# A change to a kernel

A Trainium2 kernel in Tile. Each change is traced through the code before it is run; then its result is given, and at the end why.

## The inputs

From the reference program:

~~~python
kernel_name = 'mk_sandwich_d1_jaxref_r2_46a774'
_drawn_inputs = setup_inputs
def setup_inputs(seed: int=0):
    np.random.seed(seed)
    _w = jnp.asarray
    def _L0_attn_setup():
        import jax, jax.numpy as jnp
        import numpy as np
        from jax import lax
        B, T, D, H = (4, 2048, 512, 16)
        d = D // H
        key = jax.random.key(seed)
        k0, k1, k2, k3, k4 = jax.random.split(key, 5)
        s = 1.0 / np.sqrt(D)
        x = jax.random.normal(k0, (B, T, D), dtype=jnp.float32)
        Wv = jax.random.normal(k1, (D, D), dtype=jnp.float32) * s
        Wo = jax.random.normal(k2, (D, D), dtype=jnp.float32) * s
        Wg = jax.random.normal(k3, (H, D), dtype=jnp.float32) * s
        Wb = jax.random.normal(k4, (H, D), dtype=jnp.float32) * s
        return {'x': x, 'Wv': Wv, 'Wo': Wo, 'Wg': Wg, 'Wb': Wb}
    _L0_attn_in = _L0_attn_setup()
    def _L0_ffn_setup():
        import jax, jax.numpy as jnp
        import numpy as np
        LN_EPS = 0.001
        EPS = 1e-05
        QB = 128.0
        def ste_round(x):
            return x + jax.lax.stop_gradient(jnp.round(x) - x)
        key = jax.random.key(seed)
        k1, k2 = jax.random.split(key)
        x = jax.random.normal(k1, (4, 4096, 512), dtype=jnp.float32)
        weight = jax.random.normal(k2, (512, 512), dtype=jnp.float32) * 0.02
        ln_gamma = jnp.ones((512,), dtype=jnp.float32)
        ln_beta = jnp.zeros((512,), dtype=jnp.float32)
        return {'x': x, 'weight': weight, 'ln_gamma': ln_gamma, 'ln_beta': ln_beta}
    _L0_ffn_in = _L0_ffn_setup()
    _d = {'L0_attn_x': _L0_attn_in['x'], 'L0_attn_Wv': _L0_attn_in['Wv'], 'L0_attn_Wo': _L0_attn_in['Wo'], 'L0_attn_Wg': _L0_attn_in['Wg'], 'L0_attn_Wb': _L0_attn_in['Wb'], 'L0_ffn_weight': _L0_ffn_in['weight'], 'L0_ffn_ln_gamma': _L0_ffn_in['ln_gamma'], 'L0_ffn_ln_beta': _L0_ffn_in['ln_beta']}
    _x0 = _d['L0_attn_x']
    _d['L0_attn_x'] = jax.random.normal(jax.random.fold_in(jax.random.key(seed), 1), (4, 4096, 512), dtype=_x0.dtype)
    del _x0
    return _d
def setup_inputs(seed=0):
    import zlib
    import numpy as np
    out = dict(_drawn_inputs(seed))
    spreads = {'L0_ffn_ln_gamma': (1.0, 0.2), 'L0_ffn_ln_beta': (0.0, 0.1)}
    factors = {}
    for name, (base, spread) in spreads.items():
        noise = np.random.default_rng([zlib.crc32(name.encode()), seed]).standard_normal(out[name].shape)
        drawn = base * np.exp(spread * noise) if base else spread * noise
        out[name] = jnp.asarray(drawn.astype(out[name].dtype))
    for name, factor in factors.items():
        out[name] = (out[name] * factor).astype(out[name].dtype)
    return out
~~~

## The kernel

This version passes the check below.

~~~python
from contextlib import ExitStack
import concourse.bass as bass
import concourse.tile as tile
from concourse import bass_isa, mybir
from concourse.masks import make_identity
from concourse._compat import with_exitstack
F32 = mybir.dt.float32
AF = mybir.ActivationFunctionType
ALU = mybir.AluOpType
AX = mybir.AxisListType
P = 128
LN_EPS_OUTER = 1e-5
LN_EPS_FFN = 1e-3
EPS = 1e-5
QB = 128.0
ROUND = 12582912.0
@with_exitstack
def kernel_body(
    ctx: ExitStack,
    tc: tile.TileContext,
    x: bass.AP,
    wv: bass.AP,
    wo: bass.AP,
    wg: bass.AP,
    wb: bass.AP,
    wf: bass.AP,
    ln_g: bass.AP,
    ln_b: bass.AP,
    out: bass.AP,
):
    nc = tc.nc
    B, T, D = x.shape
    H = wg.shape[0]
    DH = D // H
    KC = D // P
    NCH = T // P
    NT = B * NCH
    HQ = P // DH
    NQ = H // HQ
    assert D == 512 and DH == 32 and T % P == 0
    const = ctx.enter_context(tc.tile_pool(name="const", bufs=1))
    dram = ctx.enter_context(tc.tile_pool(name="dram", bufs=1, space=bass.MemoryType.DRAM))
    psum = ctx.enter_context(tc.tile_pool(name="psum", bufs=8, space=bass.MemoryType.PSUM))
    x1_d = dram.tile([NT, P, D], F32, name="x1_d")
    xn_d = dram.tile([NT, P, D], F32, name="xn_d")
    def bank(name):
        return psum.tile([P, 512], F32, tag="bank", name=name)
    ident = const.tile([P, P], F32, name="ident")
    make_identity(nc, ident)
    mhalf = const.tile([P, H], F32, name="mhalf")
    nc.gpsimd.memset(mhalf, -0.5)
    gmax = const.tile([P, NT], F32, name="gmax")
    lng = const.tile([P, KC], F32, name="lng")
    lnb = const.tile([P, KC], F32, name="lnb")
    with nc.allow_non_contiguous_dma(reason="two short vectors, once"):
        nc.sync.dma_start(out=lng, in_=ln_g.rearrange("(k p) -> p k", p=P))
        nc.sync.dma_start(out=lnb, in_=ln_b.rearrange("(k p) -> p k", p=P))
    def bcast(ap, shape, axis):
        return ap.unsqueeze(axis).to_broadcast(shape)
    def rstd_of(pool, var, eps, name):
        t = pool.tile([P, 1], F32, tag="vpe", name=f"vpe_{name}")
        nc.gpsimd.tensor_scalar_add(t, var, eps)
        r = pool.tile([P, 1], F32, tag="rstd", name=f"rstd_{name}")
        nc.gpsimd.tensor_tensor(r, t, mhalf[:, 0:1], ALU.pow)
        return r
    def mean_var(pool, src, name):
        st = pool.tile([P, 6], F32, tag="st", name=f"st_{name}")
        nc.vector.bn_stats(st, src)
        mv = pool.tile([P, 2], F32, tag="mv", name=f"mv_{name}")
        nc.vector.bn_aggr(mv, st)
        return mv
    with ExitStack() as ph1:
        once = ph1.enter_context(tc.tile_pool(name="once", bufs=1))
        wk = ph1.enter_context(tc.tile_pool(name="wk", bufs=2))
        stat = ph1.enter_context(tc.tile_pool(name="stat", bufs=8))
        upper = once.tile([P, P], F32, name="upper")
        nc.gpsimd.memset(upper, 1.0)
        nc.gpsimd.affine_select(
            out=upper, in_=upper, compare_op=ALU.is_gt, fill=0.0,
            base=0, pattern=[[1, P]], channel_multiplier=-1,
        )
        idc = once.tile([P, DH], F32, name="idc")
        nc.vector.tensor_reduce(idc, ident.rearrange("p (c s) -> p s c", s=DH), AX.X, ALU.add)
        levels = [1, 2, 4, 8, 16]
        lmask = {}
        for k in levels:
            full = wk.tile([P, P], F32, tag="sq", name=f"full_{k}")
            nc.gpsimd.memset(full, 0.0)
            left = full.rearrange("p (i j k) -> p i j k", j=2, k=k)[:, :, 0, :]
            nb_ = P // (2 * k)
            nc.gpsimd.memset(left, 1.0)
            nc.gpsimd.affine_select(
                out=left, in_=left, compare_op=ALU.is_ge, fill=0.0,
                base=-k, pattern=[[-2 * k, nb_], [0, k]], channel_multiplier=1,
            )
            nc.gpsimd.affine_select(
                out=left, in_=left, compare_op=ALU.is_ge, fill=0.0,
                base=2 * k - 1, pattern=[[2 * k, nb_], [0, k]], channel_multiplier=-1,
            )
            lmask[k] = once.tile([P, DH], F32, name=f"lmask_{k}")
            nc.vector.tensor_reduce(
                lmask[k], full.rearrange("p (c s) -> p s c", s=DH), AX.X, ALU.add
            )
        def transposed(w, name):
            raw = once.tile([P, KC, D], F32, tag="wraw", name=f"raw_{name}")
            nc.sync.dma_start(out=raw, in_=w.rearrange("(o p) i -> p o i", p=P))
            wt = once.tile([P, KC, D], F32, name=f"wt_{name}")
            for k in range(KC):
                ps = bank(f"ps_{name}_{k}")
                for o in range(KC):
                    nc.tensor.transpose(
                        ps[:, o * P : (o + 1) * P], raw[:, o, k * P : (k + 1) * P], ident
                    )
                nc.scalar.copy(wt[:, k, :], ps)
            return wt
        wvT = transposed(wv, "wv")
        woT = transposed(wo, "wo")
        wgbT = once.tile([P, 2, KC, H], F32, name="wgbT")
        for i, w in enumerate((wg, wb)):
            raw = once.tile([H, D], F32, tag=f"wgraw{i}", name=f"raw_g{i}")
            nc.sync.dma_start(out=raw, in_=w)
            ps = bank(f"ps_g{i}")
            for k in range(KC):
                nc.tensor.transpose(
                    ps[:, k * H : (k + 1) * H], raw[:, k * P : (k + 1) * P], ident[:H, :H]
                )
            nc.scalar.copy(wgbT[:, i, :, :].rearrange("p k h -> p (k h)"), ps[:, : KC * H])
        state = []
        for b in range(B):
            s_ = once.tile([P, NQ, P], F32, name=f"state_{b}")
            nc.vector.memset(s_, 0.0)
            state.append(s_)
        nat_bd, q_bd = [], []
        for i in range(2):
            t = once.tile([P, H, P], F32, name=f"nat_bd_{i}")
            nc.vector.memset(t, 0.0)
            nat_bd.append(t)
            t = once.tile([P, H, P], F32, name=f"q_bd_{i}")
            nc.vector.memset(t, 0.0)
            q_bd.append(t)
        n_bd = {"q": 0}
        units = [(b, c) for c in range(NCH) for b in range(B)]
        cx = [dict() for _ in units]
        def prep(u):
            b, c = units[u]
            n = f"{b}_{c}"
            xt = wk.tile([P, D], F32, tag="x", name=f"x_{n}", bufs=9)
            nc.sync.dma_start(out=xt, in_=x[b, c * P : (c + 1) * P, :])
            cx[u]["x"] = xt
            mv = mean_var(stat, xt, f"a{n}")
            rs = rstd_of(stat, mv[:, 1:2], LN_EPS_OUTER, f"a{n}")
            yield
            h = wk.tile([P, D], F32, tag="r", name=f"h_{n}", bufs=8)
            nc.vector.tensor_scalar(h, xt, mv[:, 0:1], rs, ALU.subtract, ALU.mult)
            sq = wk.tile([P, D], F32, tag="sq", name=f"sq_{n}")
            nc.scalar.activation(sq, h, AF.Square)
            ss = stat.tile([P, H], F32, tag="ss", name=f"ss_{n}")
            nc.vector.tensor_reduce(ss, sq.rearrange("p (h d) -> p h d", h=H), AX.X, ALU.add)
            yield
            ps = bank(f"ps_hT_{n}")
            for k in range(KC):
                nc.tensor.transpose(ps[:, k * P : (k + 1) * P], h[:, k * P : (k + 1) * P], ident)
            hT = wk.tile([P, KC, P + 1], F32, tag="hT", name=f"hT_{n}", bufs=6)
            nc.scalar.copy(hT[:, :, 0:P], ps.rearrange("p (k t) -> p k t", k=KC))
            cx[u]["hT"] = hT
            if c > 0:
                nc.gpsimd.tensor_copy(cx[u - B]["hT"][:, :, P : P + 1], hT[:, :, 0:1])
            if c == NCH - 1:
                nc.gpsimd.memset(hT[:, :, P : P + 1], 0.0)
            cx[u]["prepped"] = True
            yield
            nc.vector.tensor_scalar_max(ss, ss, 1e-24)
            rn = stat.tile([P, H], F32, tag="rn", name=f"rn_{n}")
            nc.gpsimd.tensor_tensor(rn, ss, mhalf, ALU.pow)
            h3 = h.rearrange("p (h d) -> p h d", h=H)
            nc.gpsimd.tensor_tensor(h3, h3, bcast(rn, [P, H, DH], 2), ALU.mult)
            cx[u]["r"] = h
        def inv_a(u):
            b, c = units[u]
            n = f"{b}_{c}"
            my = cx[u]
            r = my["r"]
            ps = bank(f"ps_rT_{n}")
            for q in range(NQ):
                nc.tensor.transpose(ps[:, q * P : (q + 1) * P], r[:, q * P : (q + 1) * P], ident)
            rT = wk.tile([P, NQ, P], F32, tag="rT", name=f"rT_{n}", bufs=4)
            nc.scalar.copy(rT.rearrange("p q t -> p (q t)"), ps)
            my["rT"] = rT
            yield
            at = wk.tile([P, H, P], F32, tag="at", name=f"at_{n}", bufs=3)
            my["at"] = at
            at_by = at.rearrange("p (q j) t -> p j q t", j=HQ)
            for j in range(HQ):
                ps = bank(f"ps_gram_{n}_{j}")
                rows = slice(j * DH, (j + 1) * DH)
                for q in range(NQ):
                    nc.tensor.matmul(
                        ps[:, q * P : (q + 1) * P], lhsT=rT[rows, q, :], rhs=rT[rows, q, :],
                        start=True, stop=True,
                    )
                nc.vector.tensor_tensor(
                    at_by[:, j, :, :], ps.rearrange("p (q t) -> p q t", q=NQ),
                    bcast(upper, [P, NQ, P], 1), ALU.mult,
                )
                if j % 2:
                    yield
            while u + B < NT and not cx[u + B].get("prepped"):
                yield
            hT = my["hT"]
            ps = bank(f"ps_v_{n}")
            for k in range(KC):
                nc.tensor.matmul(
                    ps, lhsT=hT[:, k, 1 : P + 1], rhs=wvT[:, k, :],
                    start=(k == 0), stop=(k == KC - 1),
                )
            v = wk.tile([P, D], F32, tag="v", name=f"v_{n}", bufs=3)
            nc.scalar.copy(v, ps)
            my["v"] = v
            ps = bank(f"ps_gb_{n}")
            for i in range(2):
                for k in range(KC):
                    nc.tensor.matmul(
                        ps[:, i * H : (i + 1) * H], lhsT=hT[:, k, i : P + i],
                        rhs=wgbT[:, i, k, :], start=(k == 0), stop=(k == KC - 1),
                    )
            gb = stat.tile([P, 2, H], F32, tag="gb", name=f"gb_{n}")
            nc.scalar.activation(gb.rearrange("p i h -> p (i h)"), ps[:, : 2 * H], AF.Sigmoid)
            my["gate"], my["beta"] = gb[:, 0, :], gb[:, 1, :]
            nbeta = stat.tile([P, H], F32, tag="nbeta", name=f"nbeta_{n}")
            nc.scalar.mul(nbeta, gb[:, 1, :], -1.0)
            nat = nat_bd[u % 2]
            for i in range(P // DH):
                s = slice(i * DH, (i + 1) * DH)
                nc.gpsimd.tensor_tensor(
                    nat[s, :, s], at[s, :, s], bcast(nbeta[s, :], [DH, H, DH], 2), ALU.mult
                )
            yield
            yield from level(u, 1)
            yield from level(u, 2)
        def inv_b(u):
            for k in (4, 8, 16):
                yield from level(u, k)
        def level(u, k):
            b, c = units[u]
            n = f"{b}_{c}_{k}"
            my = cx[u]
            nat = nat_bd[u % 2]
            ps = bank(f"ps_x_{n}")
            for h in range(H):
                nc.tensor.matmul(
                    ps[:, h * DH : (h + 1) * DH], lhsT=nat[:, h, :],
                    rhs=idc if k == 1 else my["p"][:, h, :], start=True, stop=True,
                )
            xm = wk.tile([P, H, DH], F32, tag="xm", name=f"xm_{n}")
            nc.vector.tensor_tensor(
                xm, ps.rearrange("p (h s) -> p h s", h=H), bcast(lmask[k], [P, H, DH], 1), ALU.mult
            )
            yield
            if k == 1:
                my["p"] = wk.tile([P, H, DH], F32, tag="p", name=f"p_{n}")
                nc.gpsimd.tensor_tensor(my["p"], xm, bcast(idc, [P, H, DH], 1), ALU.add)
            else:
                ps = bank(f"ps_y_{n}")
                for h in range(H):
                    nc.tensor.matmul(
                        ps[:, h * DH : (h + 1) * DH], lhsT=my["qbd"][:, h, :], rhs=xm[:, h, :],
                        start=True, stop=True,
                    )
                p = my["p"]
                nc.vector.tensor_tensor(p, ps.rearrange("p (h s) -> p h s", h=H), p, ALU.add)
            last = k == 16
            qc = wk.tile([P, H, DH], F32, tag="qf" if last else "qc", name=f"qc_{n}")
            nc.vector.transpose(
                qc.rearrange("p h s -> p (h s)"), my["p"].rearrange("p h s -> p (h s)")
            )
            if last:
                my["q"] = qc
            else:
                qbd = q_bd[n_bd["q"] % len(q_bd)]
                n_bd["q"] += 1
                for i in range(P // DH):
                    s = slice(i * DH, (i + 1) * DH)
                    nc.scalar.copy(qbd[s, :, s], qc[s, :, :])
                my["qbd"] = qbd
            yield
        def chain(u):
            b, c = units[u]
            n = f"{b}_{c}"
            my = cx[u]
            S, rT, at, q, r = state[b], my["rT"], my["at"], my["q"], my["r"]
            ps = bank(f"ps_rs_{n}")
            for i in range(NQ):
                nc.tensor.matmul(
                    ps[:, i * P : (i + 1) * P], lhsT=rT[:, i, :], rhs=S[:, i, :],
                    start=True, stop=True,
                )
            z = wk.tile([P, D], F32, tag="z", name=f"z_{n}")
            nc.vector.tensor_tensor(z, my["v"], ps, ALU.subtract)
            rs = wk.tile([P, D], F32, tag="rs", name=f"rs_{n}")
            nc.scalar.copy(rs, ps)
            yield
            e = wk.tile([P, H, DH], F32, tag="e", name=f"e_{n}")
            for i in range(P // DH):
                s = slice(i * DH, (i + 1) * DH)
                if i:
                    ps = bank(f"ps_ae_{n}_{i}")
                    for h in range(H):
                        nc.tensor.matmul(
                            ps[s, h * DH : (h + 1) * DH], lhsT=at[: i * DH, h, s],
                            rhs=e[: i * DH, h, :], start=True, stop=True,
                        )
                    nc.vector.tensor_tensor(z[s, :], z[s, :], ps[s, :], ALU.subtract)
                    yield
                ps = bank(f"ps_tz_{n}_{i}")
                for h in range(H):
                    hs = slice(h * DH, (h + 1) * DH)
                    nc.tensor.matmul(
                        ps[s, hs], lhsT=q[s, h, :], rhs=z[s, hs], start=True, stop=True
                    )
                nc.vector.tensor_tensor(
                    e[s, :, :], ps[s, :].rearrange("p (h d) -> p h d", h=H),
                    bcast(my["beta"][s, :], [DH, H, DH], 2), ALU.mult,
                )
                yield
            if c < NCH - 1:
                ps = bank(f"ps_ds_{n}")
                for i in range(NQ):
                    nc.tensor.matmul(
                        ps[:, i * P : (i + 1) * P], lhsT=r[:, i * P : (i + 1) * P],
                        rhs=e[:, i * HQ : (i + 1) * HQ, :].rearrange("p h d -> p (h d)"),
                        start=True, stop=True,
                    )
                for i in range(P // DH):
                    s = slice(i * DH, (i + 1) * DH)
                    nc.vector.tensor_tensor(
                        S[s, :, s], ps[s, :].rearrange("p (q d) -> p q d", q=NQ)[:, :, s],
                        S[s, :, s], ALU.add,
                    )
                yield
            ps = bank(f"ps_o_{n}")
            for h in range(H):
                nc.tensor.matmul(
                    ps[:, h * DH : (h + 1) * DH], lhsT=at[:, h, :], rhs=e[:, h, :],
                    start=True, stop=True,
                )
            nc.vector.tensor_tensor(rs, rs, ps, ALU.add)
            rs3 = rs.rearrange("p (h d) -> p h d", h=H)
            nc.gpsimd.tensor_tensor(rs3, rs3, bcast(my["gate"], [P, H, DH], 2), ALU.mult)
            my["o"] = rs
        def post(u):
            b, c = units[u]
            n = f"{b}_{c}"
            my = cx[u]
            o = my["o"]
            ps = bank(f"ps_oT_{n}")
            for k in range(KC):
                nc.tensor.transpose(ps[:, k * P : (k + 1) * P], o[:, k * P : (k + 1) * P], ident)
            oT = wk.tile([P, KC, P], F32, tag="oT", name=f"oT_{n}")
            nc.scalar.copy(oT.rearrange("p k t -> p (k t)"), ps)
            yield
            ps = bank(f"ps_wo_{n}")
            for k in range(KC):
                nc.tensor.matmul(
                    ps, lhsT=oT[:, k, :], rhs=woT[:, k, :], start=(k == 0), stop=(k == KC - 1)
                )
            y = wk.tile([P, D], F32, tag="y", name=f"y_{n}")
            nc.scalar.copy(y, ps)
            mv = mean_var(stat, y, f"b{n}")
            rs = rstd_of(stat, mv[:, 1:2], LN_EPS_OUTER, f"b{n}")
            yield
            nc.vector.tensor_scalar(y, y, mv[:, 0:1], rs, ALU.subtract, ALU.mult)
            x1 = my["x"]
            nc.gpsimd.tensor_tensor(x1, x1, y, ALU.add)
            nc.sync.dma_start(out=x1_d[u], in_=x1)
            yield
            mv = mean_var(stat, x1, f"c{n}")
            rs = rstd_of(stat, mv[:, 1:2], LN_EPS_OUTER, f"c{n}")
            yield
            h = wk.tile([P, D], F32, tag="y", name=f"h2_{n}")
            nc.vector.tensor_scalar(h, x1, mv[:, 0:1], rs, ALU.subtract, ALU.mult)
            mv = mean_var(stat, h, f"d{n}")
            rs = rstd_of(stat, mv[:, 1:2], LN_EPS_FFN, f"d{n}")
            yield
            h3 = wk.tile([P, D], F32, tag="h3", name=f"h3_{n}")
            nc.vector.tensor_scalar(h3, h, mv[:, 0:1], rs, ALU.subtract, ALU.mult)
            ps = bank(f"ps_xn_{n}")
            for k in range(KC):
                nc.tensor.transpose(ps[:, k * P : (k + 1) * P], h3[:, k * P : (k + 1) * P], ident)
            xn = wk.tile([P, D], F32, tag="xn", name=f"xn_{n}")
            for k in range(KC):
                nc.scalar.activation(
                    xn[:, k * P : (k + 1) * P], ps[:, k * P : (k + 1) * P], AF.Identity,
                    bias=lnb[:, k : k + 1], scale=lng[:, k : k + 1],
                )
            nc.vector.tensor_reduce(
                gmax[:, u : u + 1], xn, AX.X, ALU.max, apply_absolute_value=True
            )
            nc.sync.dma_start(out=xn_d[u], in_=xn)
        for slot in range(-B - 2, NT + 1):
            gens = [
                f(slot + d)
                for f, d in ((prep, B + 2), (chain, 0), (inv_b, 1), (inv_a, 2), (post, -1))
                if 0 <= slot + d < NT
            ]
            while gens:
                gens = [g for g in gens if next(g, 0) is None]
    with ExitStack() as ph2:
        once = ph2.enter_context(tc.tile_pool(name="once2", bufs=1))
        io = ph2.enter_context(tc.tile_pool(name="io", bufs=4))
        wk = ph2.enter_context(tc.tile_pool(name="wk2", bufs=3))
        stat = ph2.enter_context(tc.tile_pool(name="stat2", bufs=6))
        wq = once.tile([P, KC, D], F32, name="wq")
        nc.sync.dma_start(out=wq, in_=wf.rearrange("(k p) u -> p k u", p=P))
        part = once.tile([P, 1], F32, name="part")
        nc.vector.tensor_reduce(
            part, wq.rearrange("p k u -> p (k u)"), AX.X, ALU.add, apply_absolute_value=True
        )
        beta = once.tile([P, 1], F32, name="beta")
        nc.gpsimd.partition_all_reduce(beta, part, P, bass_isa.ReduceOp.add)
        nc.vector.tensor_scalar_mul(beta, beta, 1.0 / (D * D))
        rbeta = once.tile([P, 1], F32, name="rbeta")
        nc.vector.tensor_scalar_add(rbeta, beta, EPS)
        nc.vector.reciprocal(rbeta, rbeta)
        nc.vector.tensor_scalar(wq, wq, rbeta, ROUND, ALU.mult, ALU.add)
        nc.vector.tensor_scalar(wq, wq, ROUND, 1.0, ALU.subtract, ALU.min)
        nc.vector.tensor_scalar_max(wq, wq, -1.0)
        gpart = once.tile([P, 1], F32, name="gpart")
        nc.vector.tensor_reduce(gpart, gmax, AX.X, ALU.max)
        gamma = once.tile([P, 1], F32, name="gamma")
        nc.gpsimd.partition_all_reduce(gamma, gpart, P, bass_isa.ReduceOp.max)
        qs = once.tile([P, 1], F32, name="qs")
        nc.vector.reciprocal(qs, gamma)
        nc.vector.tensor_scalar_mul(qs, qs, QB)
        ys = once.tile([P, 1], F32, name="ys")
        nc.vector.tensor_scalar(ys, gamma, beta, 1.0 / QB, ALU.mult, ALU.mult)
        ys2 = once.tile([P, 1], F32, name="ys2")
        nc.vector.tensor_scalar(ys2, ys, ys, None, ALU.mult)
        for u, (b, c) in enumerate(units):
            xn = io.tile([P, D], F32, tag="xn", name=f"xq_{u}")
            nc.sync.dma_start(out=xn, in_=xn_d[u])
            x1 = io.tile([P, D], F32, tag="x1", name=f"x1_{u}")
            nc.scalar.dma_start(out=x1, in_=x1_d[u])
            nc.vector.tensor_scalar(xn, xn, qs, QB - EPS, ALU.mult, ALU.min)
            nc.vector.tensor_scalar_max(xn, xn, -QB + EPS)
            ps = bank(f"ps_f_{u}")
            for k in range(KC):
                nc.tensor.matmul(
                    ps, lhsT=xn[:, k * P : (k + 1) * P], rhs=wq[:, k, :],
                    start=(k == 0), stop=(k == KC - 1),
                )
            y = wk.tile([P, D], F32, tag="y", name=f"yf_{u}")
            nc.scalar.activation(y, ps, AF.Identity, scale=ys)
            mv = mean_var(stat, y, f"f{u}")
            rs = rstd_of(stat, mv[:, 1:2], LN_EPS_OUTER, f"f{u}")
            nc.vector.tensor_scalar(y, y, mv[:, 0:1], rs, ALU.subtract, ALU.mult)
            nc.gpsimd.tensor_tensor(y, y, x1, ALU.add)
            nc.sync.dma_start(out=out[b, c * P : (c + 1) * P, :], in_=y)
_INS = [
    "L0_attn_x", "L0_attn_Wv", "L0_attn_Wo", "L0_attn_Wg", "L0_attn_Wb",
    "L0_ffn_weight", "L0_ffn_ln_gamma", "L0_ffn_ln_beta",
]
def kernel(**inputs):
    import numpy as _np
    import concourse.bacc as _bacc
    import concourse.tile as _tile
    from concourse import mybir as _mybir
    from concourse.bass_utils import run_bass_kernel_spmd as _run
    nc = _bacc.Bacc("TRN2", target_bir_lowering=False, num_devices=1)
    arrays, args = {}, []
    for name in _INS:
        a = _np.ascontiguousarray(inputs[name])
        arrays[f"in_{name}_dram"] = a
        args.append(nc.dram_tensor(f"in_{name}_dram", a.shape, _mybir.dt.from_np(a.dtype), kind="ExternalInput").ap())
    shape = tuple(inputs["L0_attn_x"].shape)
    args.append(nc.dram_tensor("out_0_dram", shape, _mybir.dt.float32, kind="ExternalOutput").ap())
    with _tile.TileContext(nc) as tc:
        kernel_body(tc, *args)
    r = _run(nc, [arrays], core_ids=[0])
    return r.results[0]["out_0_dram"]
~~~

## The check

Each version is built for the chip and then run in the instruction-level simulator with its race detector on. The run must end, and the outputs must be finite and agree with the reference within bounds. A version can fail by a data race, a semaphore race, a deadlock, NaN or inf, wrong values, a read of memory that it has not written, or a refusal by the build. The simulator fills memory that was never written with NaN and refuses most reads of bytes that still belong to an earlier tile. Tile gives a tile its slot at its first write; tiles of one tag take their slots in the order in which the code first writes them, while other ready work may be reordered; a deadlock over slots is found when the kernel is built.

## Change 1, to the kernel above

~~~diff
--- before.py
+++ after.py
@@ -37,7 +37,7 @@
     NT = B * NCH
     HQ = P // DH
     NQ = H // HQ
-    assert D == 512 and DH == 32 and T % P == 0
+    assert D == 512 and DH == 32 and T % P == 0 and B % 2 == 0
     const = ctx.enter_context(tc.tile_pool(name="const", bufs=1))
     dram = ctx.enter_context(tc.tile_pool(name="dram", bufs=1, space=bass.MemoryType.DRAM))
     psum = ctx.enter_context(tc.tile_pool(name="psum", bufs=8, space=bass.MemoryType.PSUM))
@@ -79,78 +79,51 @@
             out=upper, in_=upper, compare_op=ALU.is_gt, fill=0.0,
             base=0, pattern=[[1, P]], channel_multiplier=-1,
         )
-        idc = once.tile([P, DH], F32, name="idc")
-        nc.vector.tensor_reduce(idc, ident.rearrange("p (c s) -> p s c", s=DH), AX.X, ALU.add)
-        levels = [1, 2, 4, 8, 16]
-        lmask = {}
-        for k in levels:
-            full = wk.tile([P, P], F32, tag="sq", name=f"full_{k}")
-            nc.gpsimd.memset(full, 0.0)
-            left = full.rearrange("p (i j k) -> p i j k", j=2, k=k)[:, :, 0, :]
-            nb_ = P // (2 * k)
-            nc.gpsimd.memset(left, 1.0)
-            nc.gpsimd.affine_select(
-                out=left, in_=left, compare_op=ALU.is_ge, fill=0.0,
-                base=-k, pattern=[[-2 * k, nb_], [0, k]], channel_multiplier=1,
-            )
-            nc.gpsimd.affine_select(
-                out=left, in_=left, compare_op=ALU.is_ge, fill=0.0,
-                base=2 * k - 1, pattern=[[2 * k, nb_], [0, k]], channel_multiplier=-1,
-            )
-            lmask[k] = once.tile([P, DH], F32, name=f"lmask_{k}")
-            nc.vector.tensor_reduce(
-                lmask[k], full.rearrange("p (c s) -> p s c", s=DH), AX.X, ALU.add
-            )
-        def transposed(w, name):
-            raw = once.tile([P, KC, D], F32, tag="wraw", name=f"raw_{name}")
-            nc.sync.dma_start(out=raw, in_=w.rearrange("(o p) i -> p o i", p=P))
-            wt = once.tile([P, KC, D], F32, name=f"wt_{name}")
-            for k in range(KC):
-                ps = bank(f"ps_{name}_{k}")
-                for o in range(KC):
+        eye = once.tile([P, DH, DH], F32, name="eye")
+        nc.gpsimd.memset(eye, 0.0)
+        nc.gpsimd.memset(eye.rearrange("p t s -> p (t s)")[:, :: DH + 1], 1.0)
+        wvbT = once.tile([P, KC, D + H], F32, name="wvbT")
+        woT = once.tile([P, KC, D], F32, name="woT")
+        wgT = once.tile([P, KC, H], F32, name="wgT")
+        with tc.tile_pool(name="raw", bufs=2) as rawp:
+            for w, wt, n in ((wv, wvbT, "wv"), (wo, woT, "wo")):
+                raw = rawp.tile([P, KC, D], F32, tag="raw", name=f"raw_{n}")
+                nc.sync.dma_start(out=raw, in_=w.rearrange("(o p) i -> p o i", p=P))
+                for k in range(KC):
+                    ps = bank(f"ps_{n}_{k}")
+                    for o in range(KC):
+                        nc.tensor.transpose(
+                            ps[:, o * P : (o + 1) * P], raw[:, o, k * P : (k + 1) * P], ident
+                        )
+                    nc.scalar.copy(wt[:, k, 0:D], ps)
+            for w, wt, n in ((wg, wgT, "wg"), (wb, wvbT[:, :, D : D + H], "wb")):
+                raw = rawp.tile([H, D], F32, tag="raw_s", name=f"raw_{n}")
+                nc.sync.dma_start(out=raw, in_=w)
+                ps = bank(f"ps_{n}")
+                for k in range(KC):
                     nc.tensor.transpose(
-                        ps[:, o * P : (o + 1) * P], raw[:, o, k * P : (k + 1) * P], ident
+                        ps[:, k * H : (k + 1) * H], raw[:, k * P : (k + 1) * P], ident[:H, :H]
                     )
-                nc.scalar.copy(wt[:, k, :], ps)
-            return wt
-        wvT = transposed(wv, "wv")
-        woT = transposed(wo, "wo")
-        wgbT = once.tile([P, 2, KC, H], F32, name="wgbT")
-        for i, w in enumerate((wg, wb)):
-            raw = once.tile([H, D], F32, tag=f"wgraw{i}", name=f"raw_g{i}")
-            nc.sync.dma_start(out=raw, in_=w)
-            ps = bank(f"ps_g{i}")
-            for k in range(KC):
-                nc.tensor.transpose(
-                    ps[:, k * H : (k + 1) * H], raw[:, k * P : (k + 1) * P], ident[:H, :H]
-                )
-            nc.scalar.copy(wgbT[:, i, :, :].rearrange("p k h -> p (k h)"), ps[:, : KC * H])
+                nc.scalar.copy(wt, ps[:, : KC * H].rearrange("p (k h) -> p k h", k=KC))
         state = []
         for b in range(B):
             s_ = once.tile([P, NQ, P], F32, name=f"state_{b}")
             nc.vector.memset(s_, 0.0)
             state.append(s_)
-        nat_bd, q_bd = [], []
-        for i in range(2):
-            t = once.tile([P, H, P], F32, name=f"nat_bd_{i}")
-            nc.vector.memset(t, 0.0)
-            nat_bd.append(t)
-            t = once.tile([P, H, P], F32, name=f"q_bd_{i}")
-            nc.vector.memset(t, 0.0)
-            q_bd.append(t)
-        n_bd = {"q": 0}
-        units = [(b, c) for c in range(NCH) for b in range(B)]
-        cx = [dict() for _ in units]
-        def prep(u):
-            b, c = units[u]
+        pairs = [(b, c) for b in range(0, B, 2) for c in range(NCH)]
+        NP = len(pairs)
+        cx = {}
+        def prep(p, i):
+            b, c = pairs[p][0] + i, pairs[p][1]
             n = f"{b}_{c}"
+            my = cx[p, i] = {}
             xt = wk.tile([P, D], F32, tag="x", name=f"x_{n}", bufs=9)
             nc.sync.dma_start(out=xt, in_=x[b, c * P : (c + 1) * P, :])
-            cx[u]["x"] = xt
+            my["x"] = xt
             mv = mean_var(stat, xt, f"a{n}")
             rs = rstd_of(stat, mv[:, 1:2], LN_EPS_OUTER, f"a{n}")
             yield
-            h = wk.tile([P, D], F32, tag="r", name=f"h_{n}", bufs=8)
+            h = wk.tile([P, D], F32, tag="r", name=f"h_{n}", bufs=7)
             nc.vector.tensor_scalar(h, xt, mv[:, 0:1], rs, ALU.subtract, ALU.mult)
             sq = wk.tile([P, D], F32, tag="sq", name=f"sq_{n}")
             nc.scalar.activation(sq, h, AF.Square)
@@ -160,25 +133,25 @@
             ps = bank(f"ps_hT_{n}")
             for k in range(KC):
                 nc.tensor.transpose(ps[:, k * P : (k + 1) * P], h[:, k * P : (k + 1) * P], ident)
-            hT = wk.tile([P, KC, P + 1], F32, tag="hT", name=f"hT_{n}", bufs=6)
+            hT = wk.tile([P, KC, P + 1], F32, tag="hT", name=f"hT_{n}", bufs=5)
             nc.scalar.copy(hT[:, :, 0:P], ps.rearrange("p (k t) -> p k t", k=KC))
-            cx[u]["hT"] = hT
+            my["hT"] = hT
             if c > 0:
-                nc.gpsimd.tensor_copy(cx[u - B]["hT"][:, :, P : P + 1], hT[:, :, 0:1])
+                nc.gpsimd.tensor_copy(cx[p - 1, i]["hT"][:, :, P : P + 1], hT[:, :, 0:1])
             if c == NCH - 1:
                 nc.gpsimd.memset(hT[:, :, P : P + 1], 0.0)
-            cx[u]["prepped"] = True
+            my["prepped"] = True
             yield
             nc.vector.tensor_scalar_max(ss, ss, 1e-24)
             rn = stat.tile([P, H], F32, tag="rn", name=f"rn_{n}")
             nc.gpsimd.tensor_tensor(rn, ss, mhalf, ALU.pow)
             h3 = h.rearrange("p (h d) -> p h d", h=H)
             nc.gpsimd.tensor_tensor(h3, h3, bcast(rn, [P, H, DH], 2), ALU.mult)
-            cx[u]["r"] = h
-        def inv_a(u):
-            b, c = units[u]
+            my["r"] = h
+        def grams(p, i):
+            b, c = pairs[p][0] + i, pairs[p][1]
             n = f"{b}_{c}"
-            my = cx[u]
+            my = cx[p, i]
             r = my["r"]
             ps = bank(f"ps_rT_{n}")
             for q in range(NQ):
@@ -187,131 +160,116 @@
             nc.scalar.copy(rT.rearrange("p q t -> p (q t)"), ps)
             my["rT"] = rT
             yield
-            at = wk.tile([P, H, P], F32, tag="at", name=f"at_{n}", bufs=3)
+            at = wk.tile([P, H, P], F32, tag="at", name=f"at_{n}", bufs=4)
             my["at"] = at
             at_by = at.rearrange("p (q j) t -> p j q t", j=HQ)
-            for j in range(HQ):
-                ps = bank(f"ps_gram_{n}_{j}")
-                rows = slice(j * DH, (j + 1) * DH)
+            for j0 in range(0, HQ, 2):
+                pss = [bank(f"ps_gram_{n}_{j0 + j}") for j in range(2)]
                 for q in range(NQ):
-                    nc.tensor.matmul(
-                        ps[:, q * P : (q + 1) * P], lhsT=rT[rows, q, :], rhs=rT[rows, q, :],
-                        start=True, stop=True,
+                    for j in range(2):
+                        rows = slice((j0 + j) * DH, (j0 + j + 1) * DH)
+                        nc.tensor.matmul(
+                            pss[j][:, q * P : (q + 1) * P], lhsT=rT[rows, q, :],
+                            rhs=rT[rows, q, :], start=True, stop=True,
+                        )
+                for j in range(2):
+                    nc.vector.tensor_tensor(
+                        at_by[:, j0 + j, :, :], pss[j].rearrange("p (q t) -> p q t", q=NQ),
+                        bcast(upper, [P, NQ, P], 1), ALU.mult,
                     )
-                nc.vector.tensor_tensor(
-                    at_by[:, j, :, :], ps.rearrange("p (q t) -> p q t", q=NQ),
-                    bcast(upper, [P, NQ, P], 1), ALU.mult,
-                )
-                if j % 2:
-                    yield
-            while u + B < NT and not cx[u + B].get("prepped"):
+                yield
+            while c + 1 < NCH and not cx[p + 1, i].get("prepped"):
                 yield
             hT = my["hT"]
-            ps = bank(f"ps_v_{n}")
-            for k in range(KC):
-                nc.tensor.matmul(
-                    ps, lhsT=hT[:, k, 1 : P + 1], rhs=wvT[:, k, :],
+            half = D // 2
+            v = wk.tile([P, D], F32, tag="v", name=f"v_{n}", bufs=4)
+            my["v"] = v
+            ps = bank(f"ps_v0_{n}")
+            for k in range(KC):
+                nc.tensor.matmul(
+                    ps[:, :half], lhsT=hT[:, k, 1 : P + 1], rhs=wvbT[:, k, :half],
                     start=(k == 0), stop=(k == KC - 1),
                 )
-            v = wk.tile([P, D], F32, tag="v", name=f"v_{n}", bufs=3)
-            nc.scalar.copy(v, ps)
-            my["v"] = v
-            ps = bank(f"ps_gb_{n}")
+            nc.scalar.copy(v[:, :half], ps[:, :half])
+            ps = bank(f"ps_v1_{n}")
+            for k in range(KC):
+                nc.tensor.matmul(
+                    ps[:, : half + H], lhsT=hT[:, k, 1 : P + 1], rhs=wvbT[:, k, half:],
+                    start=(k == 0), stop=(k == KC - 1),
+                )
+            for k in range(KC):
+                nc.tensor.matmul(
+                    ps[:, half + H : half + 2 * H], lhsT=hT[:, k, 0:P], rhs=wgT[:, k, :],
+                    start=(k == 0), stop=(k == KC - 1),
+                )
+            nc.scalar.copy(v[:, half:], ps[:, :half])
+            gb = stat.tile([P, 2 * H], F32, tag="gb", name=f"gb_{n}")
+            nc.scalar.activation(gb, ps[:, half : half + 2 * H], AF.Sigmoid)
+            my["beta"], my["gate"] = gb[:, 0:H], gb[:, H : 2 * H]
+            nbeta = stat.tile([P, H], F32, tag="nbeta", name=f"nbeta_{n}")
+            nc.scalar.mul(nbeta, gb[:, 0:H], -1.0)
+            yield
+            if "nat" not in cx[p, 0]:
+                cx[p, 0]["nat"] = wk.tile([P, 2, H, DH], F32, tag="nat", name=f"nat_{p}")
+            nat = cx[p, 0]["nat"]
+            for k in range(P // DH):
+                s = slice(k * DH, (k + 1) * DH)
+                nc.gpsimd.tensor_tensor(
+                    nat[s, i, :, :], at[s, :, s], bcast(nbeta[s, :], [DH, H, DH], 2), ALU.mult
+                )
+            my["natted"] = True
+        def invert(p):
+            while not all(cx[p, i].get("natted") for i in range(2)):
+                yield
+            na = wk.tile([P, DH, DH], F32, tag="na", name=f"na_{p}")
+            nc.vector.transpose(na, cx[p, 0]["nat"].rearrange("p i h t -> p t (i h)"))
+            t = wk.tile([P, DH, DH], F32, tag="t", name=f"t_{p}")
+            nc.gpsimd.tensor_tensor(t, na, eye, ALU.add)
+            yield
+            for s in range(1, DH - 1):
+                m = DH - 1 - s
+                pr = wk.tile([P, DH * DH // 4], F32, tag="pr", name=f"pr_{p}_{s}", bufs=3)
+                pr = pr[:, : m * s].rearrange("p (t n) -> p t n", n=s)
+                nc.vector.tensor_tensor(
+                    pr, bcast(na[:, s + 1 :, s], [P, m, s], 2), bcast(t[:, s, :s], [P, m, s], 1),
+                    ALU.mult,
+                )
+                nc.vector.tensor_tensor(t[:, s + 1 :, :s], t[:, s + 1 :, :s], pr, ALU.add)
+                if s % 3 == 0:
+                    yield
+            q = wk.tile([P, 2, H, DH], F32, tag="q", name=f"q_{p}")
+            nc.vector.transpose(q.rearrange("p i h t -> p t (i h)"), t)
             for i in range(2):
-                for k in range(KC):
-                    nc.tensor.matmul(
-                        ps[:, i * H : (i + 1) * H], lhsT=hT[:, k, i : P + i],
-                        rhs=wgbT[:, i, k, :], start=(k == 0), stop=(k == KC - 1),
-                    )
-            gb = stat.tile([P, 2, H], F32, tag="gb", name=f"gb_{n}")
-            nc.scalar.activation(gb.rearrange("p i h -> p (i h)"), ps[:, : 2 * H], AF.Sigmoid)
-            my["gate"], my["beta"] = gb[:, 0, :], gb[:, 1, :]
-            nbeta = stat.tile([P, H], F32, tag="nbeta", name=f"nbeta_{n}")
-            nc.scalar.mul(nbeta, gb[:, 1, :], -1.0)
-            nat = nat_bd[u % 2]
-            for i in range(P // DH):
-                s = slice(i * DH, (i + 1) * DH)
-                nc.gpsimd.tensor_tensor(
-                    nat[s, :, s], at[s, :, s], bcast(nbeta[s, :], [DH, H, DH], 2), ALU.mult
-                )
-            yield
-            yield from level(u, 1)
-            yield from level(u, 2)
-        def inv_b(u):
-            for k in (4, 8, 16):
-                yield from level(u, k)
-        def level(u, k):
-            b, c = units[u]
-            n = f"{b}_{c}_{k}"
-            my = cx[u]
-            nat = nat_bd[u % 2]
-            ps = bank(f"ps_x_{n}")
-            for h in range(H):
-                nc.tensor.matmul(
-                    ps[:, h * DH : (h + 1) * DH], lhsT=nat[:, h, :],
-                    rhs=idc if k == 1 else my["p"][:, h, :], start=True, stop=True,
-                )
-            xm = wk.tile([P, H, DH], F32, tag="xm", name=f"xm_{n}")
-            nc.vector.tensor_tensor(
-                xm, ps.rearrange("p (h s) -> p h s", h=H), bcast(lmask[k], [P, H, DH], 1), ALU.mult
-            )
-            yield
-            if k == 1:
-                my["p"] = wk.tile([P, H, DH], F32, tag="p", name=f"p_{n}")
-                nc.gpsimd.tensor_tensor(my["p"], xm, bcast(idc, [P, H, DH], 1), ALU.add)
-            else:
-                ps = bank(f"ps_y_{n}")
-                for h in range(H):
-                    nc.tensor.matmul(
-                        ps[:, h * DH : (h + 1) * DH], lhsT=my["qbd"][:, h, :], rhs=xm[:, h, :],
-                        start=True, stop=True,
-                    )
-                p = my["p"]
-                nc.vector.tensor_tensor(p, ps.rearrange("p (h s) -> p h s", h=H), p, ALU.add)
-            last = k == 16
-            qc = wk.tile([P, H, DH], F32, tag="qf" if last else "qc", name=f"qc_{n}")
-            nc.vector.transpose(
-                qc.rearrange("p h s -> p (h s)"), my["p"].rearrange("p h s -> p (h s)")
-            )
-            if last:
-                my["q"] = qc
-            else:
-                qbd = q_bd[n_bd["q"] % len(q_bd)]
-                n_bd["q"] += 1
-                for i in range(P // DH):
-                    s = slice(i * DH, (i + 1) * DH)
-                    nc.scalar.copy(qbd[s, :, s], qc[s, :, :])
-                my["qbd"] = qbd
-            yield
-        def chain(u):
-            b, c = units[u]
+                cx[p, i]["q"] = q[:, i, :, :]
+        def chain(p, i):
+            b, c = pairs[p][0] + i, pairs[p][1]
             n = f"{b}_{c}"
-            my = cx[u]
+            my = cx[p, i]
             S, rT, at, q, r = state[b], my["rT"], my["at"], my["q"], my["r"]
             ps = bank(f"ps_rs_{n}")
-            for i in range(NQ):
-                nc.tensor.matmul(
-                    ps[:, i * P : (i + 1) * P], lhsT=rT[:, i, :], rhs=S[:, i, :],
+            for k in range(NQ):
+                nc.tensor.matmul(
+                    ps[:, k * P : (k + 1) * P], lhsT=rT[:, k, :], rhs=S[:, k, :],
                     start=True, stop=True,
                 )
             z = wk.tile([P, D], F32, tag="z", name=f"z_{n}")
             nc.vector.tensor_tensor(z, my["v"], ps, ALU.subtract)
-            rs = wk.tile([P, D], F32, tag="rs", name=f"rs_{n}")
+            rs = wk.tile([P, D], F32, tag="rs", name=f"rs_{n}", bufs=4)
             nc.scalar.copy(rs, ps)
             yield
             e = wk.tile([P, H, DH], F32, tag="e", name=f"e_{n}")
-            for i in range(P // DH):
-                s = slice(i * DH, (i + 1) * DH)
-                if i:
-                    ps = bank(f"ps_ae_{n}_{i}")
+            for k in range(P // DH):
+                s = slice(k * DH, (k + 1) * DH)
+                if k:
+                    ps = bank(f"ps_ae_{n}_{k}")
                     for h in range(H):
                         nc.tensor.matmul(
-                            ps[s, h * DH : (h + 1) * DH], lhsT=at[: i * DH, h, s],
-                            rhs=e[: i * DH, h, :], start=True, stop=True,
+                            ps[s, h * DH : (h + 1) * DH], lhsT=at[: k * DH, h, s],
+                            rhs=e[: k * DH, h, :], start=True, stop=True,
                         )
                     nc.vector.tensor_tensor(z[s, :], z[s, :], ps[s, :], ALU.subtract)
                     yield
-                ps = bank(f"ps_tz_{n}_{i}")
+                ps = bank(f"ps_tz_{n}_{k}")
                 for h in range(H):
                     hs = slice(h * DH, (h + 1) * DH)
                     nc.tensor.matmul(
@@ -324,14 +282,14 @@
                 yield
             if c < NCH - 1:
                 ps = bank(f"ps_ds_{n}")
-                for i in range(NQ):
+                for k in range(NQ):
                     nc.tensor.matmul(
-                        ps[:, i * P : (i + 1) * P], lhsT=r[:, i * P : (i + 1) * P],
-                        rhs=e[:, i * HQ : (i + 1) * HQ, :].rearrange("p h d -> p (h d)"),
+                        ps[:, k * P : (k + 1) * P], lhsT=r[:, k * P : (k + 1) * P],
+                        rhs=e[:, k * HQ : (k + 1) * HQ, :].rearrange("p h d -> p (h d)"),
                         start=True, stop=True,
                     )
-                for i in range(P // DH):
-                    s = slice(i * DH, (i + 1) * DH)
+                for k in range(P // DH):
+                    s = slice(k * DH, (k + 1) * DH)
                     nc.vector.tensor_tensor(
                         S[s, :, s], ps[s, :].rearrange("p (q d) -> p q d", q=NQ)[:, :, s],
                         S[s, :, s], ALU.add,
@@ -347,10 +305,11 @@
             rs3 = rs.rearrange("p (h d) -> p h d", h=H)
             nc.gpsimd.tensor_tensor(rs3, rs3, bcast(my["gate"], [P, H, DH], 2), ALU.mult)
             my["o"] = rs
-        def post(u):
-            b, c = units[u]
+        def post(p, i):
+            b, c = pairs[p][0] + i, pairs[p][1]
             n = f"{b}_{c}"
-            my = cx[u]
+            u = b * NCH + c
+            my = cx[p, i]
             o = my["o"]
             ps = bank(f"ps_oT_{n}")
             for k in range(KC):
@@ -396,12 +355,11 @@
                 gmax[:, u : u + 1], xn, AX.X, ALU.max, apply_absolute_value=True
             )
             nc.sync.dma_start(out=xn_d[u], in_=xn)
-        for slot in range(-B - 2, NT + 1):
-            gens = [
-                f(slot + d)
-                for f, d in ((prep, B + 2), (chain, 0), (inv_b, 1), (inv_a, 2), (post, -1))
-                if 0 <= slot + d < NT
-            ]
+        for slot in range(-2, NP + 1):
+            todo = ((prep, slot + 2), (chain, slot), (grams, slot + 1), (post, slot - 1))
+            gens = [f(p, i) for f, p in todo if 0 <= p < NP for i in range(2)]
+            if 0 <= slot + 1 < NP:
+                gens.append(invert(slot + 1))
             while gens:
                 gens = [g for g in gens if next(g, 0) is None]
     with ExitStack() as ph2:
@@ -435,7 +393,8 @@
         nc.vector.tensor_scalar(ys, gamma, beta, 1.0 / QB, ALU.mult, ALU.mult)
         ys2 = once.tile([P, 1], F32, name="ys2")
         nc.vector.tensor_scalar(ys2, ys, ys, None, ALU.mult)
-        for u, (b, c) in enumerate(units):
+        for u in range(NT):
+            b, c = divmod(u, NCH)
             xn = io.tile([P, D], F32, tag="xn", name=f"xq_{u}")
             nc.sync.dma_start(out=xn, in_=xn_d[u])
             x1 = io.tile([P, D], F32, tag="x1", name=f"x1_{u}")
~~~

### Trace

1. Hunks in order.
 - The assert gains `B % 2 == 0`.
 - `idc`, `lmask`, `wvT`, `wgbT`, `nat_bd`, `q_bd` and their `once` tiles go. `eye`, `wvbT`, `woT` and `wgT` arrive, with a nested pool `raw` (bufs=2, tags `raw` and `raw_s`).
 - `units` becomes `pairs`, b-pair outer and c inner; `cx` is keyed `(p, i)`.
 - `prep`: `r` bufs 8→7, `hT` 6→5.
 - `inv_a` becomes `grams`: `at` bufs 4, two gram banks at once, v split over two banks, `nat` in `wk`.
 - `level`/`inv_b` become `invert`: tags `na`, `t`, `pr`, `q`.
 - `chain`: loop names change, `rs` bufs 4. `post`: `u = b * NCH + c`. The slot loop and the phase 2 indices change.

2. Does the substitution give the right inverse? `upper` keeps t > s, so `nat[s,i,h,t]` = -beta_s·K[s,t]. The 32x32 vector transpose of view `p t (i h)` takes block t with column (i h), giving `na[(i h), t, s]`, strictly lower in (t, s). `t` starts as `na + eye`. At trip s=1, m=30: rows 2..31, column 0 gain na[t,1]·T[1,0]. At s=15, m=16 the product has 240 elements; at s=16, m=15 it is again 240, under the 256 in `pr`. The last trip is s=30, m=1. Row s is final when it is read. The second transpose gives `q[s,i,h,t]` = T[t,s], the layout `lhsT=q[s, h, :]` needs. The algebra closes.

3. Is `eye` a full diagonal? The flat view of 1024 elements stepped by 33 names 32 elements, 0 to 1023. The zero memset covers the rest. Closed.

4. Gate and beta: `wvbT[:, :, D:D+H]` holds wb and is multiplied with `hT[:, k, 1 : P + 1]`, as before; `wgT` takes `hT[:, k, 0:P]`. Columns 256:272 are beta and 272:288 gate, matching `gb[:, 0:H]` and `gb[:, H : 2 * H]`. Both groups share one bank, but the first has finished before the second starts. The Trainium skill's PSUM page says a later start clears bits and leaves data, so the finished columns survive.

5. Gram banks: row tile `j0` writes only `pss[0]` and `j0+1` only `pss[1]`. Two row tiles therefore do not write one bank together. Both banks are read within the same step, so the ring of eight holds no bank across a yield.

6. Slot lifetimes, in slot s.
 - `x`: pairs s-1 to s+2 are live, 8 tiles of 9.
 - `r`: new index 2s+5 displaces 2s-2, pair s-1, whose chain ended in the previous slot.
 - `hT`: 2s+5 displaces 2s, pair s, whose `grams` ended in slot s-1.
 - `at`, `rT`, `v` (4): index 2s+3 displaces 2s-1, pair s-1, finished.
 - `rs` (4): displaces pair s-2, posted in slot s-1.
 - `q` (2): q(s+1) displaces q(s-1), finished.
 - `y` (2): h2_0 displaces y_0, last read two rounds earlier.
 No cycle over slots appears.

7. Can the waiting loops spin for ever? `grams(s+1)` waits for `cx[s+2,i]["prepped"]`; `prep(s+2)` is in the same slot, comes first in the list and sets it in its third step. At c = NCH-1 the wait is skipped and column P is zeroed in `prep`. `invert` waits for `natted`, set at the end of both `grams`. Both end.

8. First writes: `nat` gets all four partition blocks for both i before `natted`. `cx[p - 1, i]` for c>0 is the same batch at chunk c-1. `gmax`, `x1_d` and `xn_d` are filled for u = 0..127 and read back by `divmod(u, NCH)`. No unwritten read appears.

9. Does SBUF hold it? Bytes per partition, NT=128.
 - `const`: 512 + 64 + 512 and two short vectors, about 1.2 K.
 - `once`: 512 + 4096 + 8448 + 8192 + 256 + 8192 = 29696.
 - `wk`: x 18432, r 14336, sq 4096, hT about 10400, rT 8192, at 32768, v 8192, nat 8192, na 8192, t 8192, pr 3072, q 8192, z 4096, rs 8192, e 4096, oT, y, h3, xn 16384. The sum is 165024.
 - `stat`: about 3584.
 Without `raw` the total is about 199500.
 - `raw`: 2 × (8192 + 2048) = 20480.
 With it the total is about 219980.
 The Trainium skill's SBUF page leaves about 208 KiB, 212992 bytes. As calibration, the old version sums to about 71424 + 135360 + 3584 + 1200 = 211568, which fits.

10. Does `raw` coexist with the full `wk`? `wk = ph1.enter_context(...)` and `stat` are entered before `with tc.tile_pool(name="raw", bufs=2)` and close after it. Each tag owns `bufs` slots sized to its largest tile, so a pool is a fixed region of known total. If `wk` holds its region from its entry, `raw` lies on top of `once`, `wk` and `stat`, with about 13.5 KB left against 20 KB needed. Its early close then frees nothing that `wk` could use. If slots were placed lazily over the whole memory, the total would be 199500 and fit. The printed lines favour the scoped region, but the allocator's lines are not shown.

11. Operands: `nc.vector.transpose` takes strided three-dimensional views, where the old call took flat ones; the Trainium skill does not say this is refused. Other new operands are SBUF-only on GpSimd, and PSUM is read by vector or scalar.

12. Weighing: dataflow, slots and values close. The one open fault is space: a nested pool of 20480 bytes above pools that leave about 13.5 KB. It would be met at build, before anything runs. The forecast is a refusal for space, with a pass if pool space is placed lazily; in that case the strided transposes would be the riskiest access, closed by the block layout of step 2.

Verdict before the run: the build refuses it (chance of passing: 42 in 100).

### Result

The version was refused by the build.

~~~text
ValueError: Not enough space for pool "raw" with 20 kb per partition, max_allocated=0 in MemoryType.SB. There was 13.0625 kb per partition left
  Pool allocated at kernel.py:88
  line 436, in kernel: kernel_body(tc, *args)
~~~

## Trying a fix

Steps 9 and 10 found this fault: pool "raw" needs 2 × (8192 + 2048) bytes, the message's 20 kb, against 13.0625 kb left. One slot per tag needs 10 kb and suffices, since each weight is fully transposed before the next one's transposes.

~~~diff
--- before.py
+++ after.py
@@ -86,5 +86,5 @@
         woT = once.tile([P, KC, D], F32, name="woT")
         wgT = once.tile([P, KC, H], F32, name="wgT")
-        with tc.tile_pool(name="raw", bufs=2) as rawp:
+        with tc.tile_pool(name="raw", bufs=1) as rawp:
             for w, wt, n in ((wv, wvbT, "wv"), (wo, woT, "wo")):
                 raw = rawp.tile([P, KC, D], F32, tag="raw", name=f"raw_{n}")
~~~

The pool falls to 10 kb and fits in 13.0625 kb. `raw_wo` waits for the transposes of `raw_wv`, and `raw_wb` for those of `raw_wg`; neither wait depends on a later tile, so no cycle forms. No working pool shrinks, so the slot counts of step 6 stand. The remaining risk is a fault hidden behind the refusal, chiefly the three-dimensional strided views given to `nc.vector.transpose`; their block layout agrees with step 2, which makes a pass likely. Chance of passing: 77 in 100.

The patched version passed the check.

The run confirms that 10 kb fits, that one slot per tag causes no deadlock, and that the strided `nc.vector.transpose` views are accepted; the patched version was not run on a chip. The patch cures the fault for the check. It gives up, within each of the tags `raw` and `raw_s`, the change's freedom to load the second weight while the first is still being transposed; `raw_s` alone could have kept two slots, since 8192 + 2 × 2048 = 12288 bytes also fit.

## Why change 1 failed

Pools in scope together are charged in full, whether or not a tile has been written; the refusal shows this, since `wk` and `stat` have no tile written when `raw` opens. The old kernel had no nested pool: its staging tiles sat in `once`, and the large one, `wraw`, had a single slot shared by both weights.

On a chip. The build refuses this version, so no program exists and nothing reaches a chip.

The trace in hindsight. Step 10 decided it, on step 9's sums, and both hold. Its "about 13.5 KB" left is 13536 bytes by the padded sizes, 160 more than the build counts, and the code does not show what takes them.

Step 10 left open whether a pool holds its region from entry; the refusal settles that it does. Step 11 left the strided `nc.vector.transpose` views open; the patched version keeps them unchanged and passes. It also keeps the slot counts of step 6 and the dataflow of steps 2 to 8, apart from the staging tiles' second slots, and the run showed no second fault.

To carry over. When a change adds a short-lived nested pool, add its full size to the full sizes of all pools still open at that point, written or not; entering the large working pools before the staging pool closes makes both count at once.
